# A change to a kernel

A Trainium2 kernel in raw Bass. Each change is traced through the code before it is run; then its result is given, and at the end why.

## The inputs

From the reference program:

~~~python
kernel_name = 'mk_perceiver_d2_seqx_r2_989c77'
~~~

The reference program's inputs, by name, type and shape:

~~~text
x: float32 [1, 512, 512]
ctx_1024: float32 [1, 8192, 512]
L0_xattn_W_Q: float32 [512, 512]
L0_xattn_b_Q: float32 [512]
L0_xattn_W_K: float32 [512, 512]
L0_xattn_b_K: float32 [512]
L0_xattn_W_V: float32 [512, 512]
L0_xattn_b_V: float32 [512]
L0_xattn_W_O: float32 [512, 512]
L0_xattn_b_O: float32 [512]
L0_attn_W_in: float32 [512, 512]
L0_attn_Kx: float32 [256, 1, 3]
L0_attn_Kz: float32 [256, 1, 3]
L0_attn_W_xproj: float32 [48, 256]
L0_attn_W_dt: float32 [256, 32]
L0_attn_b_dt: float32 [256]
L0_attn_A_log: float32 [256, 8]
L0_attn_D: float32 [256]
L0_attn_W_out: float32 [512, 512]
L0_ffn_wg: float32 [512, 8]
L0_ffn_W1: float32 [8, 512, 2048]
L0_ffn_b1: float32 [8, 2048]
L0_ffn_W2: float32 [8, 2048, 512]
L0_ffn_b2: float32 [8, 512]
L1_xattn_in_proj_weight: float32 [1536, 512]
L1_xattn_in_proj_bias: float32 [1536]
L1_xattn_out_w: float32 [512, 512]
L1_xattn_out_b: float32 [512]
L1_attn_Wq: float32 [512, 512]
L1_attn_Wk: float32 [512, 512]
L1_attn_Wv: float32 [512, 512]
L1_attn_Wb: float32 [512, 4]
L1_attn_conv_q: float32 [4, 512]
L1_attn_conv_k: float32 [4, 512]
L1_attn_conv_v: float32 [4, 512]
L1_attn_g_rms: float32 [128]
L1_attn_Wo: float32 [512, 512]
L1_attn_ln_g: float32 [512]
L1_attn_ln_b: float32 [512]
L1_ffn_router_w: float32 [8, 512]
L1_ffn_router_b: float32 [8]
L1_ffn_gate_w: float32 [8, 2048, 512]
L1_ffn_up_w: float32 [8, 2048, 512]
L1_ffn_down_w: float32 [8, 512, 2048]
~~~

## The kernel

This version passes the check below. Parts that the changes do not touch are left out, as marked.

~~~python
from contextlib import ExitStack, contextmanager
import concourse.bass as bass
from concourse import mybir
F32 = mybir.dt.float32
F32R = mybir.dt.float32r
I32 = mybir.dt.int32
U32 = mybir.dt.uint32
ALU = mybir.AluOpType
ACT = mybir.ActivationFunctionType
X = mybir.AxisListType.X
P = 128
TOK, D = 512, 512
TT, KD = TOK // P, D // P
KEYS = 8192
CHUNK = 512
NCHUNK = KEYS // CHUNK
KT = KEYS // P
HEADS, DH = 16, 32
EPS = 1e-5
INNER, DSTATE, DTRANK = 256, 8, 32
DHEADS = 4
CONV = 4
EXPERTS, FF = 8, 2048
CAPACITY = int(TOK / EXPERTS * 1.25) + 1
FT = FF // P
FB = FF // 512
LEVELS = 7
TILES1 = (2 * TOK + EXPERTS * (P - 1)) // P
class Mark:
    def __init__(self, lane, n):
        self.lane, self.n, self.terms = lane, n, list(lane.terms)
class Lane:
    def __init__(self, nc, ctx, name, unit=1):
        self.sem = ctx.enter_context(nc.semaphore(name))
        self.name, self.unit, self.n, self.terms = name, unit, 0, []
    def did(self, instruction):
        instruction.then_inc(self.sem, self.unit)
        self.n += self.unit
        return Mark(self, self.n)
    def now(self, open_steps=0):
        return Mark(self, self.n - open_steps * self.unit)
def wait(engine, *marks):
    for m in marks:
        value = m.n
        for register, per_turn in m.terms:
            value = register * per_turn + value
        engine.wait_ge(m.lane.sem, value)
class Core:
    def __init__(self, nc, ctx):
        self.nc, self.ctx = nc, ctx
        self.pe, self.act, self.dve, self.pool, self.sp = nc.tensor, nc.scalar, nc.vector, nc.gpsimd, nc.sync
        self.engines = [self.pe, self.act, self.dve, self.pool, self.sp]
        self.mm = Lane(nc, ctx, "pe_steps")
        self.ac = Lane(nc, ctx, "act_steps")
        self.ve = Lane(nc, ctx, "dve_steps")
        self.go = Lane(nc, ctx, "pool_steps")
        self.in_ = [Lane(nc, ctx, f"load_{k}", 16) for k in range(8)]
        self.q_in = [Lane(nc, ctx, f"load_q_{k}", 16) for k in range(2)]
        self.v_in = [Lane(nc, ctx, f"load_v_{k}", 16) for k in range(2)]
        self.out = [Lane(nc, ctx, f"store_{k}", 16) for k in range(8)]
        self.used = Lane(nc, ctx, "pieces_used")
        self.bias = Lane(nc, ctx, "load_biases", 16)
        self.lanes = [self.mm, self.ac, self.ve, self.go, self.used, self.bias, *self.q_in, *self.v_in, *self.in_, *self.out]
        self.const = {}
        for lane in self.lanes:
            self.sp.sem_inc(lane.sem, 64)
            lane.n = 64
        self.psum = ctx.enter_context(nc.psum_tensor("psum", [P, 8, 512], F32))
        self.bank = [self.psum[:, b, :] for b in range(8)]
    @contextmanager
    def loop(self, turns, steps):
        before = [lane.n for lane in self.lanes]
        with self.nc.Fori(0, turns) as turn:
            for lane, n in steps.items():
                lane.terms.append((turn, n * lane.unit))
            yield turn
            for lane in steps:
                lane.terms.pop()
        for lane, n in zip(self.lanes, before):
            made = steps.get(lane, 0) * lane.unit
            assert lane.n - n == made, (lane.name, (lane.n - n) // lane.unit, steps.get(lane, 0))
            lane.n = n + turns * made
    def barrier(self):
        for engine in self.engines:
            wait(engine, *[lane.now() for lane in self.lanes])
        self.nc.all_engine_barrier()
    def sb(self, stack, name, shape, dtype=F32):
        return stack.enter_context(self.nc.sbuf_tensor(name, shape, dtype))
def load(c, lane, to, source):
    return lane.did(c.sp.dma_start(to, source))
def split(c, high, low, source):
    m = c.ac.did(c.act.copy(high, source))
    wait(c.dve, m)
    return c.ve.did(c.dve.tensor_tensor(low, source, high.bitcast(F32), ALU.subtract))
def product(c, out, lhs, rhs, start, stop):
    c.pe.matmul(out, lhs[0], rhs[0], start=start, stop=False)
    c.pe.matmul(out, lhs[0], rhs[1], start=False, stop=False)
    return c.pe.matmul(out, lhs[1], rhs[0], start=False, stop=stop)
def project_context(c, A, S):
    with ExitStack() as st:
        raw = c.sb(st, "w_raw", [P, 2, KD, D])
        w = {n: [c.sb(st, f"w{n}_{part}", [P, 2, KD, D], F32R) for part in ("high", "low")] for n in "kv"}
# ... lines 103 to 111 left out
        for n, slot in (("k", 0), ("k", 1), ("v", 0), ("v", 1)):
            wait(c.sp, c.ve.now(1))
            m = load(c, c.in_[slot], raw[:, slot], A["w" + n][slot])
            wait(c.act, m)
# ... lines 116 to 121 left out
        def load_chunk(n, u):
            wait(c.sp, c.go.now())
            load(c, c.in_[4 + u], cx[:], A["ctx"][bass.ds(n * P, P), :].rearrange("p (k n) -> p k n", k=KD))
        def chunk(n, u, has_next=True):
            wait(c.act, c.in_[4 + u].now(), c.mm.now(per_chunk))
            m = c.ac.did(c.act.copy(cparts[:, u, 0], cx[:]))
# ... lines 128 to 130 left out
            for l in range(2):
                for b in range(KD):
# ... lines 133 to 136 left out
                    made = c.mm.did(last)
                    wait(c.act, made, c.out[b].now())
                    high = c.ac.did(c.act.activation(kparts[:, b, 0, :], bank, ACT.Identity, bias=bk[:, l, b:b + 1]))
                    wait(c.dve, high)
                    low = c.ve.did(c.dve.scalar_tensor_tensor(kparts[:, b, 1, :], bank, bk[:, l, b:b + 1], kparts[:, b, 0, :].bitcast(F32), ALU.add, ALU.subtract))
                    wait(c.act, low)
                    for part in range(2):
                        c.out[b].did(c.act.dma_start(S["k"][l, part, b * P:(b + 1) * P, bass.ds(n * CHUNK, CHUNK)], kparts[:, b, part, :].bitcast(F32)))
# ... lines 145 to 147 left out
                for t in range(CHUNK // P):
# ... lines 149 to 152 left out
                    made = c.mm.did(last)
                    wait(c.dve, made)
                    c.ve.did(c.dve.tensor_tensor(vrow[:, l, :, t, :], bank.rearrange("p (h d) -> p h d", h=HEADS), bv[:, l, :].rearrange("p (h d) -> p h d", h=HEADS), ALU.add))
                wait(c.sp, c.ve.now())
                c.out[4 + l].did(c.sp.dma_start(
                    S["v"][l].rearrange("h p t d -> p h (t d)")[:, :, bass.ds(n * (CHUNK // P) * DH, CHUNK // P * DH)],
                    vrow[:, l].rearrange("p h t d -> p h (t d)")))
        load_chunk(0, 0)
        steps = {c.mm: 2 * per_chunk, c.ac: 2 * 9, c.ve: 2 * per_chunk, c.go: 2, c.in_[4]: 1, c.in_[5]: 1,
                 **{c.out[s]: 2 * 2 * 2 for s in range(4)}, c.out[4]: 2, c.out[5]: 2}
# ... lines 163 to 168 left out
def normalize(c, st, x, name):
    xn = c.sb(st, name + "_rows", [P, TT, D])
    xt = c.sb(st, name + "_cols", [P, KD, TOK])
    stats = c.sb(st, name + "_stats", [P, TT, 6])
    mv = c.sb(st, name + "_mv", [P, TT, 2])
    std = c.sb(st, name + "_std", [P, TT, 2])
    for t in range(TT):
        m = c.ve.did(c.dve.bn_stats(stats[:, t, :], x[:, t, :]))
    wait(c.dve, m)
    for t in range(TT):
        m = c.ve.did(c.dve.bn_aggr(mv[:, t, :], stats[:, t, :]))
    wait(c.dve, m)
    m = c.ve.did(c.dve.tensor_scalar(std[:, :, 0], mv[:, :, 1], EPS, None, ALU.add))
    wait(c.act, m)
    m = c.ac.did(c.act.activation(std[:, :, 1], std[:, :, 0], ACT.Sqrt))
    wait(c.dve, m)
    m = c.ve.did(c.dve.reciprocal(std[:, :, 0], std[:, :, 1]))
    wait(c.dve, m)
    for t in range(TT):
        m = c.ve.did(c.dve.tensor_scalar(xn[:, t, :], x[:, t, :], mv[:, t, 0:1], std[:, t, 0:1], ALU.subtract, ALU.mult))
    wait(c.pe, m)
    to_columns(c, xt, xn)
    return xn, xt
def to_columns(c, xt, xn):
    for k in range(KD):
        for t in range(TT):
            last = c.pe.transpose(c.bank[k][:, t * P:(t + 1) * P], xn[:, t, k * P:(k + 1) * P], c.ident[:])
        m = c.mm.did(last)
        wait(c.act, m)
        c.ac.did(c.act.copy(xt[:, k, :], c.bank[k][:]))
def linear_t(c, bank, w, xt, b, kd=KD):
    for k in range(kd):
        last = c.pe.matmul(bank, w[:, k, b * P:(b + 1) * P], xt[:, k, :], start=k == 0, stop=k == kd - 1)
    return c.mm.did(last)
def add_rows(c, x, at, w, bias=None, kd=KD):
    for t in range(TT):
        for k in range(kd):
            last = c.pe.matmul(c.bank[t][:], at[:, k, t * P:(t + 1) * P], w[:, k, :], start=k == 0, stop=k == kd - 1)
        m = c.mm.did(last)
        wait(c.dve, m)
        m = c.ve.did(c.dve.tensor_tensor(x[:, t, :], c.bank[t][:], x[:, t, :], ALU.add))
        if bias is not None:
            wait(c.dve, m)
            c.ve.did(c.dve.tensor_tensor(x[:, t, :], x[:, t, :], bias, ALU.add))
def cross_attention(c, A, S, x, l):
    with ExitStack() as st:
        with ExitStack() as st2:
# ... lines 216 to 224 left out
            for b in range(KD):
# ... lines 226 to 231 left out
                m = c.ve.did(c.dve.tensor_tensor(qparts[:, b, 1, :], qf[:, b, :], qparts[:, b, 0, :].bitcast(F32), ALU.subtract))
                wait(c.sp, m)
                for part in range(2):
                    c.out[7].did(c.sp.dma_start(S["q"][l, part, b * P:(b + 1) * P, :], qparts[:, b, part, :].bitcast(F32)))
            c.barrier()
        KROWS = 3 * DH + 1
        QUADS, PARTS = KT // 4, 4
        PART = KEYS // PARTS
# ... lines 240 to 252 left out
        for s in range(2):
            c.ve.did(c.dve.tensor_copy(ks[s][3 * DH:KROWS, :], c.ones[3 * DH:KROWS, 0:1].to_broadcast([1, KEYS])))
        def load_k(h, s, part):
            for at, which in ((0, 0), (1, 1), (2, 0)):
                c.in_[4 * s + part].did(c.sp.dma_start(ks[s][at * DH:(at + 1) * DH, part * PART:(part + 1) * PART].bitcast(F32),
                                                       S["k"][l, which, bass.ds(h * DH, DH), part * PART:(part + 1) * PART]))
        def load_q(h, s):
            for at, which in ((0, 0), (1, 0), (2, 1)):
                c.q_in[s].did(c.sp.dma_start(qs[s][at * DH:(at + 1) * DH, :].bitcast(F32), S["q"][l, which, bass.ds(h * DH, DH), :]))
        def load_v(h, s):
            c.v_in[s].did(c.sp.dma_start(vs[s][:], S["v"][l].rearrange("h p t d -> (h p) (t d)")[bass.ds(h * P, P), :].rearrange("p (t d) -> p t d", d=DH)))
        def first_pass(s, t, read):
            bank = c.bank[P1_BANK + t % 3]
            if t % (KT // PARTS) == 0:
                wait(c.pe, c.in_[4 * s + t // (KT // PARTS)].now())
            wait(c.pe, read[-3])
            m = c.mm.did(c.pe.matmul(bank[:], ks[s][0:3 * DH, t * P:(t + 1) * P], qs[s][0:3 * DH, :], start=True, stop=True))
            wait(c.dve, m, read[-2])
            if t > 1:
                op = c.dve.tensor_tensor(run_max[:, t % 2, :], bank[:], run_max[:, t % 2, :], ALU.max)
            else:
                op = c.dve.tensor_copy(run_max[:, t % 2, :], bank[:])
            read.append(c.ve.did(op))
        def merge_maxima():
            wait(c.dve, c.ve.now())
            return c.ve.did(c.dve.tensor_tensor(run_max[:, 0, :], run_max[:, 0, :], run_max[:, 1, :], ALU.max))
        def shift_columns(merged):
            wait(c.pe, merged)
            for t in range(TT):
                last = c.pe.transpose(c.bank[P1_BANK][:, t * P:(t + 1) * P], run_max[:, 0, t * P:(t + 1) * P], c.ident[:])
            m = c.mm.did(last)
            wait(c.dve, m)
            return c.ve.did(c.dve.tensor_reduce(col_max[:], c.bank[P1_BANK][:].rearrange("p (t n) -> p t n", t=TT), X, ALU.max))
        def shift_row(s, columns):
            wait(c.pe, columns)
            for t in range(TT):
                last = c.pe.matmul(c.bank[P1_BANK + 1][3 * DH:KROWS, t * P:(t + 1) * P], col_max[:, t:t + 1], c.ident[:], start=True, stop=True)
            m = c.mm.did(last)
            wait(c.dve, m)
            return c.ve.did(c.dve.tensor_scalar(qs[s][3 * DH:KROWS, :], c.bank[P1_BANK + 1][3 * DH:KROWS, :], -1.0, None, ALU.mult))
        def second_pass(s, t, exps):
            wait(c.pe, exps[-3])
            bank = c.bank[(t + s) % 3]
            m = c.mm.did(c.pe.matmul(bank[:], ks[s][:, t * P:(t + 1) * P], qs[s][:], start=True, stop=True))
            wait(c.act, m)
            exps.append(c.ac.did(c.act.activation(pt[:, t % 8, :], bank[:], ACT.Exp)))
        def weigh(s, quad, exp_done, is_v):
            wait(c.pe, exp_done)
            bank = c.bank[OUT_BANK if is_v else SUM_BANK]
            for j in range(4):
                t = 4 * quad + j
                lhs = vs[s][:, t, :] if is_v else c.ones[:, 0:DH]
                last = c.pe.matmul(bank[j * DH:(j + 1) * DH, :], lhs, pt[:, t % 8, :], start=quad == 0, stop=quad == QUADS - 1)
            return c.mm.did(last)
        def weigh_last(s, exp_done):
            weigh(s, QUADS - 1, exp_done, True)
            return weigh(s, QUADS - 1, exp_done, False)
        def take_partials(weighed):
            wait(c.dve, weighed)
            c.ve.did(c.dve.tensor_copy(partial[:, 0, :], c.bank[OUT_BANK][:]))
            return c.ve.did(c.dve.tensor_copy(partial[:, 1, :], c.bank[SUM_BANK][:]))
        def finish_head(h, taken):
            wait(c.pe, taken)
            out, sums = c.bank[P1_BANK][:, 0:TT * DH], c.bank[P1_BANK][:, TT * DH:TT * DH + TT]
            for t in range(TT):
                c.pe.matmul(out[:, t * DH:(t + 1) * DH], partial[:, 0, t * P:(t + 1) * P], c.fold[:], start=True, stop=True)
                last = c.pe.matmul(sums[:, t:t + 1], partial[:, 1, t * P:(t + 1) * P], c.fold[:, 0:1], start=True, stop=True)
            m = c.mm.did(last)
            wait(c.dve, m)
            m = c.ve.did(c.dve.reciprocal(total[:], sums))
            wait(c.dve, m)
            return c.ve.did(c.dve.tensor_tensor(rows[:, :, bass.ds(h * DH, DH)], out.rearrange("p (t d) -> p t d", t=TT),
                                                total[:, :, None].to_broadcast([P, TT, DH]), ALU.mult))
        def head(h, s, has_previous=True, has_next=True, loads=True):
            n = 1 - s
            exps = [c.ac.now(1), c.ac.now(), c.ac.now()]
            last_exp = exps[-1]
            read, columns = [], None
            tiles = list(range(KT)) if has_next else []
            wait(c.pe, c.ve.now(), c.v_in[s].now())
            def next_tiles(count):
                for _ in range(min(count, len(tiles))):
                    first_pass(n, tiles.pop(0), read)
            for quad in range(QUADS):
                weighs = exps[-1]
                second_pass(s, 4 * quad, exps)
                if quad == 0:
# ... lines 340 to 343 left out
                    if has_next:
                        wait(c.sp, c.mm.now())
                        load_v(h + 1, n)
                    continue
# ... lines 348 to 357 left out
                if loads and (quad + 1) % (QUADS // PARTS) == 0:
                    wait(c.sp, c.mm.now())
                    load_k(h + 2, s, quad // (QUADS // PARTS))
                    if quad == QUADS - 1:
                        load_q(h + 2, s)
                if quad == 1:
                    if has_previous:
                        wait(c.pe, taken)
                    weigh(s, 0, weighs, True)
                    weigh(s, 0, weighs, False)
                    read += 3 * [finish_head(h - 1, taken) if has_previous else c.ve.now()]
                    if has_next:
                        wait(c.pe, c.q_in[n].now())
                    next_tiles(3)
                    continue
# ... lines 373 to 389 left out
        read = 3 * [c.ve.now()]
        wait(c.pe, c.q_in[0].now(), c.ve.now())
        for t in range(KT):
            first_pass(0, t, read)
        shift_row(0, shift_columns(merge_maxima()))
        head(0, 0, has_previous=False)
        steps = {c.mm: 2 * (KT + KT + 2 * QUADS + 1 + 2), c.ac: 2 * KT, c.ve: 2 * (2 + 2 + KT + 2 + 1),
                 c.v_in[0]: 1, c.v_in[1]: 1, c.q_in[0]: 3, c.q_in[1]: 3, **{lane: 3 for lane in c.in_}}
        PEELED = 4
# ... lines 399 to 404 left out
        finish_head(HEADS - 1, take_partials(weigh_last(1, c.ac.now())))
        wait(c.pe, c.ve.now(), c.bias.now())
        wait(c.dve, c.bias.now())
        to_columns(c, at, rows)
        wait(c.pe, c.ac.now())
        add_rows(c, x, at, wo, bo[:])
        c.barrier()
def silu_conv(c, out, padded, taps, ntap, scratch):
    m = c.ve.did(c.dve.tensor_scalar(scratch, padded[:, 0:TOK], taps[:, 0:1], None, ALU.mult))
    for j in range(1, ntap):
        wait(c.dve, m)
        m = c.ve.did(c.dve.scalar_tensor_tensor(scratch, padded[:, j:j + TOK], taps[:, j:j + 1], scratch, ALU.mult, ALU.add))
    wait(c.act, m)
    return c.ac.did(c.act.activation(out, scratch, ACT.Silu))
def softplus(c, out, v, tmp):
    m = c.ve.did(c.dve.tensor_scalar(tmp, v, -1.0, None, ALU.mult))
    wait(c.dve, m)
    m = c.ve.did(c.dve.tensor_tensor(tmp, v, tmp, ALU.max))
    wait(c.act, m)
    m = c.ac.did(c.act.activation(tmp, tmp, ACT.Exp, scale=-1.0))
    wait(c.act, m)
    m = c.ac.did(c.act.activation(tmp, tmp, ACT.Ln, bias=1.0))
    wait(c.dve, m)
    return c.ve.did(c.dve.scalar_tensor_tensor(out, v, 0.0, tmp, ALU.max, ALU.add))
def selective_scan(c, A, x):
    CB = INNER // P
    with ExitStack() as st:
# ... lines 432 to 451 left out
        ready = m
        wait(c.dve, ready)
        for b in range(KD):
            for edge in (0, TOK + 1):
                c.ve.did(c.dve.memset(padded[:, b, edge:edge + 1], 0.0))
        _, xt = normalize(c, st, x, "ln_s")
        wait(c.pe, ready, c.ac.now())
        for b in range(KD):
            m = linear_t(c, c.bank[b][:], w_in, xt, b)
# ... lines 461 to 467 left out
        for bank, lo, n in ((4, 0, DTRANK), (5, DTRANK, DSTATE), (6, DTRANK + DSTATE, DSTATE)):
# ... lines 469 to 521 left out
        c.barrier()
def route(c, st, A, xt, l, wr, br):
    n = f"route{l}_"
    logits = c.sb(st, n + "logits", [P, TT, EXPERTS])
# ... lines 526 to 557 left out
        last = c.pe.matmul(c.bank[6][:, 0:EXPERTS], c.ones[:], chosen[:, s, :], start=s == 0, stop=s == TT - 1)
    m = c.mm.did(last)
    wait(c.dve, m)
    c.ve.did(c.dve.tensor_copy(count[:], c.bank[6][:, 0:EXPERTS]))
    m = c.ve.did(c.dve.tensor_copy(rank[:], c.bank[5][:, 0:TT * EXPERTS].rearrange("p (t e) -> p t e", t=TT)))
    wait(c.dve, m)
    return rank, count
def expert_tiles(c, st, A, x, xn, pos, gate, l, tiles, expert_of):
    n = f"moe{l}_"
    two = l == 1
    pieces = (3 if two else 2) * FB
    ring = 6 if two else 8
    used = c.used
    piece = c.sb(st, n + "piece", [P, ring, KD, 512])
    sel = c.sb(st, n + "sel", [P, TT, P])
    selw = c.sb(st, n + "selw", [P, TT, P])
    sel2 = c.sb(st, n + "sel2", [P, TT, P])
    selwt = c.sb(st, n + "selwt", [P, TOK])
    slots = c.sb(st, n + "slots", [P, P])
    xg = c.sb(st, n + "xg", [P, KD, P])
    h = c.sb(st, n + "h", [P, FF])
    ht = c.sb(st, n + "ht", [P, FT, P])
    yrow = c.sb(st, n + "yrow", [P, D])
    if not two:
        bias1 = c.sb(st, n + "bias1", [P, FT])
        bias2 = c.sb(st, n + "bias2", [P, D])
    m = c.ve.did(c.dve.tensor_scalar(slots[:], c.iota[:], -float(P), None, ALU.add))
    ve_turn = 1 + TT * (5 if two else 2) + (FB if two else 0) + 1 + TT
    ac_turn = 2 + FB + (FB if two else FT)
    mm_turn = 2 + FB + (0 if two else 0) + 1
    steps = {c.ve: ve_turn, c.ac: ac_turn, c.mm: mm_turn, used: pieces}
    for r in range(ring):
        steps[c.in_[r]] = pieces // ring
    if not two:
        steps[c.bias] = 2
    with c.loop(tiles, steps) as turn:
        expert = expert_of(turn)
        if not two:
            wait(c.sp, c.ac.now(), c.ve.now())
            load(c, c.bias, bias1[:], A[n + "b1"][bass.ds(expert * P, P), :])
            load(c, c.bias, bias2[:], A[n + "b2"][bass.ds(expert * P, P), :])
            biases = c.bias.now()
        arrived = []
        for w in range(pieces):
            slot = w % ring
            wait(c.sp, used.now(ring - 1 - w))
            arrived.append(load(c, c.in_[slot], piece[:, slot], A[n + "w"][bass.ds((expert * pieces + w) * P, P), :].rearrange("p (k n) -> p k n", k=KD)))
        wait(c.dve, c.mm.now(), c.ve.now())
        m = c.ve.did(c.dve.tensor_scalar(slots[:], slots[:], float(P), None, ALU.add))
        wait(c.dve, m)
        for t in range(TT):
            c.ve.did(c.dve.tensor_scalar(sel[:, t, :], slots[:], pos[0][:, t:t + 1], None, ALU.is_equal))
            m = c.ve.did(c.dve.tensor_scalar(selw[:, t, :], slots[:], pos[0][:, t:t + 1], gate[0][:, t:t + 1], ALU.is_equal, ALU.mult))
            if two:
                wait(c.dve, m)
                c.ve.did(c.dve.scalar_tensor_tensor(sel[:, t, :], slots[:], pos[1][:, t:t + 1], sel[:, t, :], ALU.is_equal, ALU.add))
                m = c.ve.did(c.dve.tensor_scalar(sel2[:, t, :], slots[:], pos[1][:, t:t + 1], gate[1][:, t:t + 1], ALU.is_equal, ALU.mult))
                wait(c.dve, m)
                m = c.ve.did(c.dve.tensor_tensor(selw[:, t, :], selw[:, t, :], sel2[:, t, :], ALU.add))
        wait(c.pe, m, c.ac.now())
        for t in range(TT):
            last = c.pe.transpose(c.bank[4][:, t * P:(t + 1) * P], selw[:, t, :], c.ident[:])
        made = c.mm.did(last)
        for k in range(KD):
            for t in range(TT):
                last = c.pe.matmul(c.bank[5][:, k * P:(k + 1) * P], xn[:, t, k * P:(k + 1) * P], sel[:, t, :], start=t == 0, stop=t == TT - 1)
        gathered = c.mm.did(last)
        wait(c.act, gathered)
        m = c.ac.did(c.act.copy(xg[:], c.bank[5][:].rearrange("p (k n) -> p k n", k=KD)))
        wait(c.act, made)
        c.ac.did(c.act.copy(selwt[:], c.bank[4][:]))
        wait(c.pe, m)
        def hidden(fb):
            outs = []
            for which in range(2 if two else 1):
                w = fb * 2 + which if two else fb
                bank = c.bank[2 * (fb % 2) + which]
                wait(c.pe, arrived[w])
                for k in range(KD):
                    last = c.pe.matmul(bank[:], xg[:, k, :], piece[:, w % ring, k, :], start=k == 0, stop=k == KD - 1)
                outs.append(used.did(last))
            wait(c.act, outs[0])
            part = h[:, fb * 512:(fb + 1) * 512]
            if not two:
                return c.ac.did(c.act.copy(part, c.bank[2 * (fb % 2)][:]))
            m = c.ac.did(c.act.activation(part, c.bank[2 * (fb % 2)][:], ACT.Silu))
            wait(c.dve, m, outs[1])
            return c.ve.did(c.dve.tensor_tensor(part, part, c.bank[2 * (fb % 2) + 1][:], ALU.mult))
        def turn_hidden(fb, made):
            wait(c.pe, made)
            bank = c.bank[6 + fb % 2]
            wait(c.pe, c.ac.now(1) if two else c.ac.now(FT // FB + 1))
            for j in range(FT // FB):
                last = c.pe.transpose(bank[:, j * P:(j + 1) * P], h[:, (fb * (FT // FB) + j) * P:(fb * (FT // FB) + j + 1) * P], c.ident[:])
            m = c.mm.did(last)
            wait(c.act, m)
            if two:
                return c.ac.did(c.act.copy(ht[:, fb * 4:(fb + 1) * 4, :], bank[:].rearrange("p (j n) -> p j n", j=4)))
            if fb == 0:
                wait(c.act, biases)
            for j in range(FT // FB):
                f = fb * (FT // FB) + j
                m = c.ac.did(c.act.activation(ht[:, f, :], bank[:, j * P:(j + 1) * P], ACT.Gelu, bias=bias1[:, f:f + 1]))
            return m
        before = None
        for fb in range(FB):
            if fb >= 2:
                wait(c.pe, c.ve.now(1) if two else c.ac.now(0))
            made = hidden(fb)
            if fb:
                turned = turn_hidden(fb - 1, before)
            before = made
        turned = turn_hidden(FB - 1, before)
        wait(c.pe, turned)
        for db in range(FB):
            w = pieces - FB + db
            wait(c.pe, arrived[w])
            for j in range(4):
                f = db * 4 + j
                last = c.pe.matmul(c.bank[5][:], ht[:, f, :], piece[:, w % ring, j, :], start=f == 0, stop=f == FT - 1)
            m = used.did(last)
        wait(c.dve, m)
        if two:
            m = c.ve.did(c.dve.tensor_copy(yrow[:], c.bank[5][:]))
        else:
            wait(c.dve, biases)
            m = c.ve.did(c.dve.tensor_tensor(yrow[:], c.bank[5][:], bias2[:], ALU.add))
        wait(c.pe, m, c.ac.now())
        for t in range(TT):
            last = c.pe.matmul(c.bank[t][:], selwt[:, t * P:(t + 1) * P], yrow[:], start=True, stop=True)
        m = c.mm.did(last)
        wait(c.dve, m)
        for t in range(TT):
            m = c.ve.did(c.dve.tensor_tensor(x[:, t, :], c.bank[t][:], x[:, t, :], ALU.add))
        wait(c.pe, m)
    c.barrier()
def experts_top1(c, A, x):
    with ExitStack() as st:
        wr = c.sb(st, "wr0", [P, KD, EXPERTS])
        br = c.sb(st, "br0", [P, TT, EXPERTS])
        small = c.sb(st, "small0", [P, 6, TT])
        prod = c.sb(st, "prod0", [P, TT, EXPERTS])
        ready = load(c, c.in_[0], wr[:], A["moe0_router"])
        c.ve.did(c.dve.memset(br[:], 0.0))
        xn, xt = normalize(c, st, x, "ln_m0")
        wait(c.pe, ready, c.ac.now())
        logits, best, hot = route(c, st, A, xt, 0, wr, br[:])
        rank, _ = ranks(c, st, 0, hot[:, :, 0, :])
        for t in range(TT):
            m = c.ve.did(c.dve.tensor_scalar(prod[:, t, :], logits[:, t, :], best[:, t, 0:1], None, ALU.subtract))
        wait(c.act, m)
        m = c.ac.did(c.act.activation(prod[:], prod[:], ACT.Exp))
        wait(c.dve, m)
        total, weight, r, e, valid, slot = (small[:, k, :] for k in range(6))
        m = c.ve.did(c.dve.tensor_reduce(total, prod[:], X, ALU.add))
        wait(c.dve, m)
        c.ve.did(c.dve.reciprocal(weight, total))
        m = c.ve.did(c.dve.tensor_tensor(prod[:], hot[:, :, 0, :], rank[:], ALU.mult))
        wait(c.dve, m)
        m = c.ve.did(c.dve.tensor_reduce(r, prod[:], X, ALU.add))
        wait(c.dve, m)
        m = c.ve.did(c.dve.tensor_tensor(prod[:], hot[:, :, 0, :], c.iota[:, None, 0:EXPERTS].to_broadcast([P, TT, EXPERTS]), ALU.mult))
        wait(c.dve, m)
        m = c.ve.did(c.dve.tensor_reduce(e, prod[:], X, ALU.add))
        c.ve.did(c.dve.tensor_scalar(valid, r, float(CAPACITY), None, ALU.is_le))
        wait(c.dve, c.ve.now())
        m = c.ve.did(c.dve.scalar_tensor_tensor(slot, e, float(P), r, ALU.mult, ALU.add))
        wait(c.dve, m)
        m = c.ve.did(c.dve.tensor_tensor(slot, slot, valid, ALU.mult))
        wait(c.dve, m)
        m = c.ve.did(c.dve.tensor_scalar(slot, slot, -1.0, None, ALU.add))
        wait(c.dve, m)
        expert_tiles(c, st, A, x, xn, [slot], [weight], 0, EXPERTS, lambda turn: turn)
def experts_top2(c, A, x):
    with ExitStack() as st:
        wr = c.sb(st, "wr1", [P, KD, EXPERTS])
        br = c.sb(st, "br1", [P, TT, EXPERTS])
        small = c.sb(st, "small1", [P, 5, TT])
        prod = c.sb(st, "prod1", [P, TT, EXPERTS])
        chosen = c.sb(st, "chosen1", [P, TT, EXPERTS])
        tile_of = c.sb(st, "tile_of", [P, 4, EXPERTS])
        owner = c.sb(st, "owner", [1, TILES1, EXPERTS])
        ownerf = c.sb(st, "ownerf", [1, TILES1])
        owneri = c.sb(st, "owneri", [1, TILES1], I32)
        load(c, c.in_[0], wr[:], A["moe1_router"])
        for t in range(TT):
            ready = load(c, c.in_[0], br[:, t, :], A["moe1_router_b"].partition_broadcast(P))
        xn, xt = normalize(c, st, x, "ln_m1")
        wait(c.pe, ready, c.ac.now())
        wait(c.dve, ready)
        logits, best, hot = route(c, st, A, xt, 1, wr, br[:])
        m = c.ve.did(c.dve.tensor_tensor(chosen[:], hot[:, :, 0, :], hot[:, :, 1, :], ALU.add))
        rank, count = ranks(c, st, 1, chosen)
        d, w1, w2, slot1, slot2 = (small[:, k, :] for k in range(5))
        m = c.ve.did(c.dve.tensor_tensor(d, best[:, :, 1], best[:, :, 0], ALU.subtract))
        wait(c.act, m)
# ... lines 754 to 760 left out
        need, end, start, part = (tile_of[:, k, :] for k in range(4))
# ... lines 762 to 774 left out
        for j, slot in ((0, slot1), (1, slot2)):
# ... lines 776 to 786 left out
        m = c.ve.did(c.dve.tensor_copy(owneri[:], ownerf[:]))
        wait(c.sp, m)
        expert_tiles(c, st, A, x, xn, [slot1, slot2], [w1, w2], 1, TILES1,
                     lambda turn: c.sp.value_load(owneri[0:1, bass.ds(turn, 1)], min_val=0, max_val=EXPERTS - 1))
def delta_rule(c, A, x):
    with ExitStack() as st:
# ... lines 793 to 807 left out
        ready = load(c, c.in_[0], ln[:, 1, :], A["d_lnb"].partition_broadcast(P))
        c.ve.did(c.dve.memset(padded[:, :, 0:CONV - 1], 0.0))
        xn, xt = normalize(c, st, x, "ln_d")
        wait(c.pe, ready, c.ac.now())
        wait(c.dve, ready)
        for i in range(3):
            for b in range(DHEADS):
# ... lines 815 to 852 left out
        def four(bank, lhs, rhs):
            for h in range(DHEADS):
                last = c.pe.matmul(bank[:, h * P:(h + 1) * P], lhs(h), rhs(h), start=True, stop=True)
            return c.mm.did(last)
        def four_transposes(bank, of):
            for h in range(DHEADS):
                last = c.pe.transpose(bank[:, h * P:(h + 1) * P], of(h), c.ident[:])
            return c.mm.did(last)
        for t in range(TT):
# ... lines 862 to 867 left out
            m2 = four(c.bank[1], lambda h: k[:, h, at], lambda h: q[:, h, at])
            wait(c.dve, m2)
            c.ve.did(c.dve.tensor_tensor(qk[:, t], heads_of(c.bank[1]), over_heads(c.upto), ALU.mult))
            m2 = four_transposes(c.bank[2], lambda h: v[:, h, at])
            wait(c.act, m2)
            c.ac.did(c.act.copy(flat(vrow[:, t]), c.bank[2][:]))
            m2 = four_transposes(c.bank[3], lambda h: k[:, h, at])
            wait(c.act, m2)
            c.ac.did(c.act.copy(flat(krow[:, t]), c.bank[3][:]))
            wait(c.pe, m)
            m2 = four_transposes(c.bank[4], lambda h: below[:, t, h, :])
            wait(c.dve, m2)
            m = c.ve.did(c.dve.tensor_copy(flat(below_t[:, t]), c.bank[4][:]))
            wait(c.dve, m)
# ... lines 882 to 886 left out
        for level in range(1, LEVELS):
            for t in range(TT):
# ... lines 889 to 897 left out
                m2 = four(c.bank[4 * r + 2], lambda h: prod[:, r, h, :], lambda h: inv_t[:, t, h, :])
                wait(c.dve, m2)
                c.ve.did(c.dve.tensor_tensor(inv[:, t], inv[:, t], heads_of(c.bank[4 * r + 1]), ALU.subtract))
                c.ve.did(c.dve.tensor_tensor(inv_t[:, t], inv_t[:, t], heads_of(c.bank[4 * r + 2]), ALU.subtract))
        c.barrier()
        S = c.sb(st, "d_state", [P, DHEADS, P])
# ... lines 904 to 970 left out
        for which, op in ((0, ALU.mult), (1, ALU.add)):
# ... lines 972 to 976 left out
def perceiver(nc, A, out, stages=range(1, 8)):
    with ExitStack() as ctx:
        c = Core(nc, ctx)
        scratch = {
            "k": nc.dram_tensor("k_parts", [2, 2, D, KEYS], F32, kind="Internal").ap(),
            "v": nc.dram_tensor("v_heads", [2, HEADS, P, KT, DH], F32, kind="Internal").ap(),
            "q": nc.dram_tensor("q_parts", [2, 2, D, TOK], F32, kind="Internal").ap(),
            "heads": nc.dram_tensor("head_outputs", [D, TOK], F32, kind="Internal").ap(),
# ... lines 985 to 989 left out
        c.ident, c.ones, c.iota, c.upto, c.lower, c.level0, c.fold, c.pick = (
            c.const[n] for n in ("ident", "ones", "iota", "upto", "lower", "level0", "fold", "pick"))
# ... lines 992 to 1011 left out
CONST_AT, CONST_COLS = {}, 0
# ... lines 1013 to 1016 left out
def constants(np):
    i, j = np.arange(P)[:, None], np.arange(P)[None, :]
    level = [(i // (2 << n) == j // (2 << n)) & ((i >> n) % 2 == 1) & ((j >> n) % 2 == 0) for n in range(LEVELS)]
    parts = {
        "ident": i == j, "ones": i + j >= 0, "iota": j + 0 * i, "upto": i <= j, "lower": i > j, "level0": level[0],
        "level_t": np.concatenate([m.T for m in level], 1),
        "fold": i % DH == j[:, :DH],
        "pick": np.concatenate([(i == s) & (j >= 0) for s in range(DSTATE)], 1),
    }
    return np.concatenate([parts[n].astype(np.float32) for n in CONST_AT], 1)
def arrange(np, x, ctx_1024, **w):
    def rows(a, k=None):
        return a.reshape(-1, P, a.shape[-1]).transpose(1, 0, 2)
    def column(a):
        return a.reshape(-1, P).T
    ipw, ipb = w["L1_xattn_in_proj_weight"], w["L1_xattn_in_proj_bias"]
    g, u, dn = w["L1_ffn_gate_w"], w["L1_ffn_up_w"], w["L1_ffn_down_w"]
    def in_pieces(a):
        return a.reshape(EXPERTS, KD, P, FB, 512).transpose(0, 3, 2, 1, 4).reshape(EXPERTS, FB, P, KD * 512)
    def out_pieces(a):
        return a.reshape(EXPERTS, FB, 4, P, D).transpose(0, 1, 3, 2, 4).reshape(EXPERTS, FB, P, 4 * D)
    gu = np.stack([in_pieces(g.transpose(0, 2, 1)), in_pieces(u.transpose(0, 2, 1))], 2).reshape(EXPERTS, 2 * FB, P, KD * 512)
    A = {
# ... lines 1040 to 1073 left out
def kernel(**inputs):
    import numpy as np
    import concourse.bacc as bacc
    from concourse.bass_utils import run_bass_kernel_spmd
    arrays = arrange(np, **{k: np.asarray(v) for k, v in inputs.items()})
    nc = bacc.Bacc("TRN2", target_bir_lowering=False, num_devices=1)
    aps = {name: nc.dram_tensor("in_" + name, a.shape, mybir.dt.from_np(a.dtype), kind="ExternalInput").ap() for name, a in arrays.items()}
    out = nc.dram_tensor("out", (TOK, D), F32, kind="ExternalOutput").ap()
    perceiver(nc, aps, out)
    result = run_bass_kernel_spmd(nc, [{"in_" + name: a for name, a in arrays.items()}], core_ids=[0])
    return result.results[0]["out"].reshape(1, TOK, D)
~~~

## The check

Each version is built for the chip and then run in the instruction-level simulator with its race detector on. The run must end, and the outputs must be finite and agree with the reference within bounds. A version can fail by a data race, a semaphore race, a deadlock, NaN or inf, wrong values, a read of memory that it has not written, or a refusal by the build. The simulator fills memory that was never written with NaN and refuses most reads of bytes that still belong to an earlier tile. The race detector takes semaphore waits and drains, with what follows from them, as order. Queue order serves between TensorE's matmuls and transposes, except in the row-tile case below; on another engine it does not order a compute instruction's write after an earlier compute instruction's read, whatever the distance. It also counts as data races, when nothing orders them, two engines on one PSUM bank and 32-partition quadrant, reads included; two matmuls from different row tiles of one tiling mode into one bank and quadrant; and two Pool instructions in which different Q7 cores both read or both write the same 16 partitions, the cores being counted from each operand's start partition. A wait on an engine's compute instruction covers its earlier compute instructions. Most reads of SBUF or PSUM bytes last written under another tensor's name are refused, padding included.

## Change 1, to the kernel above

~~~diff
--- before.py
+++ after.py
@@ -59,8 +59,9 @@
         self.v_in = [Lane(nc, ctx, f"load_v_{k}", 16) for k in range(2)]
         self.out = [Lane(nc, ctx, f"store_{k}", 16) for k in range(8)]
         self.used = Lane(nc, ctx, "pieces_used")
+        self.cut = Lane(nc, ctx, "pieces_split")
         self.bias = Lane(nc, ctx, "load_biases", 16)
-        self.lanes = [self.mm, self.ac, self.ve, self.go, self.used, self.bias, *self.q_in, *self.v_in, *self.in_, *self.out]
+        self.lanes = [self.mm, self.ac, self.ve, self.go, self.used, self.cut, self.bias, *self.q_in, *self.v_in, *self.in_, *self.out]
         self.const = {}
         for lane in self.lanes:
             self.sp.sem_inc(lane.sem, 64)
@@ -566,130 +567,172 @@
     n = f"moe{l}_"
     two = l == 1
     pieces = (3 if two else 2) * FB
-    ring = 6 if two else 8
-    used = c.used
-    piece = c.sb(st, n + "piece", [P, ring, KD, 512])
-    sel = c.sb(st, n + "sel", [P, TT, P])
+    RAW, CUT = (6, 3) if two else (4, 4)
+    AHEAD = 2
+    JB = FT // FB
+    raw = c.sb(st, n + "raw", [P, RAW, KD, 512])
+    cut = c.sb(st, n + "cut", [P, CUT, 2, KD, 512], F32R)
+    xparts = c.sb(st, n + "xparts", [P, 2, TT, D], F32R)
+    sel = c.sb(st, n + "sel", [P, TT, P], F32R)
     selw = c.sb(st, n + "selw", [P, TT, P])
     sel2 = c.sb(st, n + "sel2", [P, TT, P])
     selwt = c.sb(st, n + "selwt", [P, TOK])
     slots = c.sb(st, n + "slots", [P, P])
-    xg = c.sb(st, n + "xg", [P, KD, P])
+    xg = c.sb(st, n + "xg", [P, 2, KD, P], F32R)
     h = c.sb(st, n + "h", [P, FF])
-    ht = c.sb(st, n + "ht", [P, FT, P])
+    ht = c.sb(st, n + "ht", [P, 2, FT, P], F32R)
     yrow = c.sb(st, n + "yrow", [P, D])
     if not two:
         bias1 = c.sb(st, n + "bias1", [P, FT])
         bias2 = c.sb(st, n + "bias2", [P, D])
-    m = c.ve.did(c.dve.tensor_scalar(slots[:], c.iota[:], -float(P), None, ALU.add))
-    ve_turn = 1 + TT * (5 if two else 2) + (FB if two else 0) + 1 + TT
-    ac_turn = 2 + FB + (FB if two else FT)
-    mm_turn = 2 + FB + (0 if two else 0) + 1
-    steps = {c.ve: ve_turn, c.ac: ac_turn, c.mm: mm_turn, used: pieces}
-    for r in range(ring):
-        steps[c.in_[r]] = pieces // ring
-    if not two:
-        steps[c.bias] = 2
-    with c.loop(tiles, steps) as turn:
-        expert = expert_of(turn)
+        act_out = c.sb(st, n + "act_out", [P, 2, JB, P])
+    split(c, xparts[:, 0], xparts[:, 1], xn[:])
+    c.ve.did(c.dve.tensor_copy(slots[:], c.iota[:]))
+    wait(c.dve, c.ve.now())
+    def split_piece(w):
+        turn_loads = pieces // RAW
+        wait(c.act, c.in_[w % RAW].now(turn_loads - (w // RAW + 1)), c.used.now(CUT - AHEAD - 1))
+        m = c.ac.did(c.act.copy(cut[:, w % CUT, 0], raw[:, w % RAW]))
+        wait(c.dve, m)
+        c.cut.did(c.dve.tensor_tensor(cut[:, w % CUT, 1], raw[:, w % RAW], cut[:, w % CUT, 0].bitcast(F32), ALU.subtract))
+    def select(t):
+        m = c.ve.did(c.dve.tensor_scalar(sel[:, t, :], slots[:], pos[0][:, t:t + 1], None, ALU.is_equal))
+        m2 = c.ve.did(c.dve.tensor_scalar(selw[:, t, :], slots[:], pos[0][:, t:t + 1], gate[0][:, t:t + 1], ALU.is_equal, ALU.mult))
+        if two:
+            m3 = c.ve.did(c.dve.tensor_scalar(sel2[:, t, :], slots[:], pos[1][:, t:t + 1], gate[1][:, t:t + 1], ALU.is_equal, ALU.mult))
+            wait(c.dve, m)
+            c.ve.did(c.dve.scalar_tensor_tensor(sel[:, t, :], slots[:], pos[1][:, t:t + 1], sel[:, t, :].bitcast(F32), ALU.is_equal, ALU.add))
+            wait(c.dve, m3)
+            c.ve.did(c.dve.tensor_tensor(selw[:, t, :], selw[:, t, :], sel2[:, t, :], ALU.add))
+    def next_slots():
+        wait(c.dve, c.ve.now())
+        m = c.ve.did(c.dve.tensor_scalar(slots[:], slots[:], float(P), None, ALU.add))
+        wait(c.dve, m)
+    def gather():
+        wait(c.pe, c.ve.now(), c.ac.now())
+        for part in range(2):
+            for k in range(KD):
+                for t in range(TT):
+                    last = c.pe.matmul(c.bank[6 + part][:, k * P:(k + 1) * P], xparts[:, part, t, k * P:(k + 1) * P], sel[:, t, :], start=t == 0, stop=t == TT - 1)
+        m = c.mm.did(last)
+        for part in range(2):
+            wait(c.act, m)
+            m2 = c.ac.did(c.act.copy(xg[:, part], c.bank[6 + part].rearrange("p (k n) -> p k n", k=KD)))
+        return m2
+    for t in range(TT):
+        select(t)
+    for w in range(AHEAD):
+        split_piece(w + pieces)
+    gather()
+    def tile(j, has_next):
+        expert = expert_of(j)
+        room = c.ve.now()
+        gathered = c.ac.now()
         if not two:
             wait(c.sp, c.ac.now(), c.ve.now())
             load(c, c.bias, bias1[:], A[n + "b1"][bass.ds(expert * P, P), :])
             load(c, c.bias, bias2[:], A[n + "b2"][bass.ds(expert * P, P), :])
             biases = c.bias.now()
-        arrived = []
         for w in range(pieces):
-            slot = w % ring
-            wait(c.sp, used.now(ring - 1 - w))
-            arrived.append(load(c, c.in_[slot], piece[:, slot], A[n + "w"][bass.ds((expert * pieces + w) * P, P), :].rearrange("p (k n) -> p k n", k=KD)))
-        wait(c.dve, c.mm.now(), c.ve.now())
-        m = c.ve.did(c.dve.tensor_scalar(slots[:], slots[:], float(P), None, ALU.add))
-        wait(c.dve, m)
+            slot = w % RAW
+            wait(c.sp, c.cut.now(AHEAD - 1 - w + RAW))
+            load(c, c.in_[slot], raw[:, slot], A[n + "w"][bass.ds((expert * pieces + w) * P, P), :].rearrange("p (k n) -> p k n", k=KD))
+        wait(c.pe, room, gathered)
         for t in range(TT):
-            c.ve.did(c.dve.tensor_scalar(sel[:, t, :], slots[:], pos[0][:, t:t + 1], None, ALU.is_equal))
-            m = c.ve.did(c.dve.tensor_scalar(selw[:, t, :], slots[:], pos[0][:, t:t + 1], gate[0][:, t:t + 1], ALU.is_equal, ALU.mult))
-            if two:
-                wait(c.dve, m)
-                c.ve.did(c.dve.scalar_tensor_tensor(sel[:, t, :], slots[:], pos[1][:, t:t + 1], sel[:, t, :], ALU.is_equal, ALU.add))
-                m = c.ve.did(c.dve.tensor_scalar(sel2[:, t, :], slots[:], pos[1][:, t:t + 1], gate[1][:, t:t + 1], ALU.is_equal, ALU.mult))
-                wait(c.dve, m)
-                m = c.ve.did(c.dve.tensor_tensor(selw[:, t, :], selw[:, t, :], sel2[:, t, :], ALU.add))
-        wait(c.pe, m, c.ac.now())
-        for t in range(TT):
-            last = c.pe.transpose(c.bank[4][:, t * P:(t + 1) * P], selw[:, t, :], c.ident[:])
-        made = c.mm.did(last)
-        for k in range(KD):
-            for t in range(TT):
-                last = c.pe.matmul(c.bank[5][:, k * P:(k + 1) * P], xn[:, t, k * P:(k + 1) * P], sel[:, t, :], start=t == 0, stop=t == TT - 1)
-        gathered = c.mm.did(last)
-        wait(c.act, gathered)
-        m = c.ac.did(c.act.copy(xg[:], c.bank[5][:].rearrange("p (k n) -> p k n", k=KD)))
-        wait(c.act, made)
-        c.ac.did(c.act.copy(selwt[:], c.bank[4][:]))
-        wait(c.pe, m)
+            last = c.pe.transpose(c.bank[7][:, t * P:(t + 1) * P], selw[:, t, :], c.ident[:])
+        turned = c.mm.did(last)
+        wait(c.act, turned)
+        weights_turned = c.ac.did(c.act.copy(selwt[:], c.bank[7]))
+        read = {}
+        def piece(w, matmuls):
+            if has_next or w + AHEAD < pieces:
+                split_piece(w + AHEAD)
+            wait(c.pe, c.cut.now(AHEAD if has_next else min(AHEAD, pieces - 1 - w)))
+            return c.used.did(matmuls([cut[:, w % CUT, part] for part in range(2)]))
+        def into_hidden(bank):
+            def matmuls(parts):
+                for k in range(KD):
+                    last = product(c, bank, [xg[:, part, k, :] for part in range(2)], [p[:, k, :] for p in parts], k == 0, k == KD - 1)
+                return last
+            return matmuls
         def hidden(fb):
-            outs = []
-            for which in range(2 if two else 1):
-                w = fb * 2 + which if two else fb
-                bank = c.bank[2 * (fb % 2) + which]
-                wait(c.pe, arrived[w])
-                for k in range(KD):
-                    last = c.pe.matmul(bank[:], xg[:, k, :], piece[:, w % ring, k, :], start=k == 0, stop=k == KD - 1)
-                outs.append(used.did(last))
-            wait(c.act, outs[0])
+            banks = [c.bank[2 * (fb % 2)], c.bank[2 * (fb % 2) + 1]]
             part = h[:, fb * 512:(fb + 1) * 512]
+            if fb >= 2:
+                wait(c.pe, read[fb - 2])
             if not two:
-                return c.ac.did(c.act.copy(part, c.bank[2 * (fb % 2)][:]))
-            m = c.ac.did(c.act.activation(part, c.bank[2 * (fb % 2)][:], ACT.Silu))
-            wait(c.dve, m, outs[1])
-            return c.ve.did(c.dve.tensor_tensor(part, part, c.bank[2 * (fb % 2) + 1][:], ALU.mult))
-        def turn_hidden(fb, made):
-            wait(c.pe, made)
-            bank = c.bank[6 + fb % 2]
-            wait(c.pe, c.ac.now(1) if two else c.ac.now(FT // FB + 1))
-            for j in range(FT // FB):
-                last = c.pe.transpose(bank[:, j * P:(j + 1) * P], h[:, (fb * (FT // FB) + j) * P:(fb * (FT // FB) + j + 1) * P], c.ident[:])
+                m = piece(fb, into_hidden(banks[0]))
+                wait(c.act, m)
+                read[fb] = c.ac.did(c.act.copy(part, banks[0]))
+                return
+            m = piece(2 * fb, into_hidden(banks[0]))
+            m2 = piece(2 * fb + 1, into_hidden(banks[1]))
+            wait(c.act, m)
+            m = c.ac.did(c.act.activation(part, banks[0], ACT.Silu))
+            wait(c.dve, m, m2)
+            read[fb] = c.ve.did(c.dve.tensor_tensor(part, part, banks[1], ALU.mult))
+        def turn_hidden(fb):
+            bank = c.bank[4 + fb % 2]
+            wait(c.pe, read[fb])
+            if fb >= 2:
+                wait(c.pe, read["t", fb - 2])
+            for j in range(JB):
+                last = c.pe.transpose(bank[:, j * P:(j + 1) * P], h[:, (fb * JB + j) * P:(fb * JB + j + 1) * P], c.ident[:])
             m = c.mm.did(last)
             wait(c.act, m)
-            if two:
-                return c.ac.did(c.act.copy(ht[:, fb * 4:(fb + 1) * 4, :], bank[:].rearrange("p (j n) -> p j n", j=4)))
-            if fb == 0:
-                wait(c.act, biases)
-            for j in range(FT // FB):
-                f = fb * (FT // FB) + j
-                m = c.ac.did(c.act.activation(ht[:, f, :], bank[:, j * P:(j + 1) * P], ACT.Gelu, bias=bias1[:, f:f + 1]))
-            return m
-        before = None
+            high, low = (ht[:, part, fb * JB:(fb + 1) * JB, :] for part in range(2))
+            source = bank.rearrange("p (j n) -> p j n", j=JB)
+            if not two:
+                if fb == 0:
+                    wait(c.act, biases)
+                source = act_out[:, fb % 2]
+                for j in range(JB):
+                    m = c.ac.did(c.act.activation(source[:, j, :], bank[:, j * P:(j + 1) * P], ACT.Gelu, bias=bias1[:, fb * JB + j:fb * JB + j + 1]))
+                wait(c.act, m)
+            m = c.ac.did(c.act.copy(high, source))
+            wait(c.dve, m)
+            read["t", fb] = c.ve.did(c.dve.tensor_tensor(low, source, high.bitcast(F32), ALU.subtract))
+        def out_of_hidden(db):
+            def matmuls(parts):
+                for i in range(JB):
+                    f = db * JB + i
+                    last = product(c, c.bank[6], [ht[:, part, f, :] for part in range(2)], [p[:, i, :] for p in parts], f == 0, f == FT - 1)
+                return last
+            return matmuls
+        wait(c.dve, turned)
+        if has_next:
+            next_slots()
         for fb in range(FB):
-            if fb >= 2:
-                wait(c.pe, c.ve.now(1) if two else c.ac.now(0))
-            made = hidden(fb)
+            hidden(fb)
             if fb:
-                turned = turn_hidden(fb - 1, before)
-            before = made
-        turned = turn_hidden(FB - 1, before)
-        wait(c.pe, turned)
+                turn_hidden(fb - 1)
+            if has_next:
+                select(fb)
+        taken = gather() if has_next else c.ac.now()
+        turn_hidden(FB - 1)
+        wait(c.pe, taken, read["t", FB - 1])
         for db in range(FB):
-            w = pieces - FB + db
-            wait(c.pe, arrived[w])
-            for j in range(4):
-                f = db * 4 + j
-                last = c.pe.matmul(c.bank[5][:], ht[:, f, :], piece[:, w % ring, j, :], start=f == 0, stop=f == FT - 1)
-            m = used.did(last)
+            m = piece(pieces - FB + db, out_of_hidden(db))
         wait(c.dve, m)
         if two:
-            m = c.ve.did(c.dve.tensor_copy(yrow[:], c.bank[5][:]))
+            m = c.ve.did(c.dve.tensor_copy(yrow[:], c.bank[6]))
         else:
             wait(c.dve, biases)
-            m = c.ve.did(c.dve.tensor_tensor(yrow[:], c.bank[5][:], bias2[:], ALU.add))
-        wait(c.pe, m, c.ac.now())
+            m = c.ve.did(c.dve.tensor_tensor(yrow[:], c.bank[6], bias2[:], ALU.add))
+        wait(c.pe, m, weights_turned)
         for t in range(TT):
-            last = c.pe.matmul(c.bank[t][:], selwt[:, t * P:(t + 1) * P], yrow[:], start=True, stop=True)
-        m = c.mm.did(last)
-        wait(c.dve, m)
-        for t in range(TT):
-            m = c.ve.did(c.dve.tensor_tensor(x[:, t, :], c.bank[t][:], x[:, t, :], ALU.add))
-        wait(c.pe, m)
+            m = c.mm.did(c.pe.matmul(c.bank[t][:], selwt[:, t * P:(t + 1) * P], yrow[:], start=True, stop=True))
+            wait(c.dve, m)
+            c.ve.did(c.dve.tensor_tensor(x[:, t, :], c.bank[t][:], x[:, t, :], ALU.add))
+    steps = {c.mm: 1 + FB + 1 + TT, c.used: pieces, c.cut: pieces,
+             c.ac: pieces + 1 + 2 + FB + FB * (1 if two else 1 + JB),
+             c.ve: 1 + TT * (5 if two else 2) + (FB if two else 0) + FB + 1 + TT,
+             **{c.in_[r]: pieces // RAW for r in range(RAW)}}
+    if not two:
+        steps[c.bias] = 2
+    with c.loop(tiles - 1, steps) as turn:
+        tile(turn, True)
+    tile(tiles - 1, False)
     c.barrier()
 def experts_top1(c, A, x):
     with ExitStack() as st:
~~~

### Trace

1. The hunks in order.
   - `Core.__init__`: one new semaphore lane `cut` ("pieces_split"), added to `self.lanes`.
   - `expert_tiles` allocations: `piece` becomes `raw` [P,RAW,KD,512] in F32 and `cut` [P,CUT,2,KD,512] in F32R, with (RAW,CUT) = (6,3) when `two`, else (4,4). `xparts`, `xg`, `ht` and `sel` become F32R, the first three with high and low parts. `act_out` is new for the top-1 layer.
   - Prologue: `split` of `xn`, `slots`, `select`, `split_piece(w + pieces)` twice, then `gather` into banks 6 and 7.
   - `tile(j, has_next)`: bias loads, `raw` loads, transposes into bank 7, hidden layers in banks 0 to 3, turned hidden in banks 4 and 5, output in bank 6, combination in banks 0 to 3.
   - `steps` is recomputed, the loop runs `tiles - 1` turns, and the last tile is emitted outside it.

2. Is there space? For `two`, `raw` is 6*8192 = 49152 bytes per partition and `cut` is 3*2*8192 = 49152. `xparts` is 16384, the four selection buffers 8192, `slots` 512, `xg` 4096, `h` 8192, `ht` 16384 and `yrow` 2048, for a total of 154112. For top-1, `raw` plus `cut` is again 98304, and the biases (2112) and `act_out` (4096) bring the total to 160320. Adding `x`, `xn`, `xt` (24576) and the full constant table (2720 columns, 10880 bytes) gives about 195776, against about 208 KiB = 212992 usable. The unprinted routing buffers have shapes of a few dozen columns where they are visible. No overflow is shown. The lanes number 27, under the 256 on the core, of which some are reserved.

3. Do the `steps` counts match the assertion in `loop`? Top-1 with `has_next`:
   - `mm`: 1 transpose group + 4 `turn_hidden` + 1 gather + 4 combinations = 10, and 1+FB+1+TT = 10.
   - `used` and `cut`: 8 each.
   - `ac`: 8 splits + 1 `selwt` + 2 `xg` + 4 copies + 4*(4+1) = 35. The formula gives 8+1+2+4+20 = 35.
   - `ve`: 1 + 4*2 + 0 + 4 + 1 + 4 = 18, as written.
   - Loads: 8//4 = 2 per slot; bias 2.

   For `two`, `ac` is 12+1+2+4+4 = 23 and `ve` is 1+20+4+4+1+4 = 34. Both agree, so the assertion holds.

4. Are the new operands legal? The products take F32R on both sides from `cut`, `xg`, `ht`, `xparts` and `sel`, each written as F32R by ACT or DVE. Each output fits one bank (512 fp32). DVE's `tensor_tensor(low, source, high.bitcast(F32))` in `turn_hidden` has one PSUM input (`bank`) when `two` and none otherwise. The last tile passes a Python integer to `bass.ds`, which is a plain slice. Nothing here is refused.

5. Prologue of the top-1 call, with pieces = 8, RAW = 4, CUT = 4. `split` has ACT read `xn`; ACT had already waited on `to_columns` matmul marks, which follow PE's wait on DVE's last write of `xn`, so it is ordered. DVE then writes `slots`, and `wait(c.dve, c.ve.now())` precedes `select`, covering `pos` and `gate` as well. `sel` and `selw` are written in full before `gather`.

6. `split_piece(8)`: `turn_loads` = 2, slot 8 % 4 = 0, and the argument of `now` is 2 - (8//4 + 1) = -1. `now(-1)` gives `lane.n + 16`, so ACT waits until `in_[0]` has had one more load than was emitted so far. `split_piece(9)` does the same on `in_[1]`. The `used` wait is `now(1)`, which is n-1 and already met. No load of `raw` precedes the loop, so both waits rely on loads that `tile` issues on SP. The design is to have a load issued later on another queue, which is workable only if SP reaches that load without needing an ACT instruction that stands at or behind this wait.

7. Does SP reach it? Call the ACT count before the first `split_piece` a. The two `copy` instructions take it to a+2, and `gather` adds two `xg` copies, making a+4. `tile(turn, True)` then begins:
   `if not two: wait(c.sp, c.ac.now(), c.ve.now())`
   At turn 0 this mark is a+4 + 0*35. The `raw` loads come after it on the same queue:
   `load(c, c.in_[slot], raw[:, slot], ...)`.
   SP therefore waits for a+4. ACT is held before its copy to a+1 by `wait(c.act, c.in_[w % RAW].now(...))`, needing in_[0] at n+16. Only SP's `raw` load in slot 0 supplies that increment, and it stands behind SP's wait. The cycle is closed.

8. Could something else release either side? `in_[0]` is incremented only by DMAs; the router load into `wr` through `in_[0]` was emitted earlier and is already counted in n. The initial `sem_inc` of 64 is counted as `lane.n = 64`. Only SP issues the `raw` loads. The bias loads would use `c.bias`, and they too stand after the wait. ACT's count comes only from its own instructions, with its `copy` behind the wait. PE waits in `gather` on `c.ac.now()`, and DVE waits for the split copy, so neither helps. In the earlier version the same bias wait was harmless: no ACT instruction emitted before it depended on a piece loaded after it.

9. Does the top-2 call have the same cycle? The bias wait is skipped there. SP's first load waits `cut.now(2-1-0+6)` = n-7, long met, and w = 11 needs n+4, the split of piece 5, which the tile performs once piece 3 is computed. That call's load ring closes. The failure belongs to the top-1 layer, which `experts_top1` invokes with `EXPERTS` tiles.

10. Is a race met before the hang in the top-1 prologue? PE's `gather` never begins, since ACT never passes a. DVE stops at the split of piece 8. The writes made before that were covered in step 5. `ranks` reads banks 5 and 6 on DVE, and nobody writes them afterwards before the stop. The insides of `route` and `ranks` are partly left out but unchanged.

11. Weighing: the SP/ACT cycle is certain on every schedule, at the first turn of the first expert loop, and nothing found comes before it. The step counts, operand types and space allow the build itself to proceed unless it detects the cycle. The forecast is that SP stays at the wait before the bias loads and ACT at its wait for `in_[0]`, so the version deadlocks.

Verdict before the run: it deadlocks (chance of passing: 3 in 100).

### Result

The version deadlocked.

~~~text
DeadlockException: Deadlock detected!
simulate(): machine quiescent with 42 timeline(s) still parked — deadlock:
  core 0 I-10594: parked on SemWait { wait: SyncWait { sync_type: semaphore, id: 100, ant_name: Some("pe_steps"), wait_mode: sem_ge_imm, wait_value: Some(3063), wait_reg: None }, receive_overhead_ns: 8 }
  core 0 I-20782: parked on SemWait { wait: SyncWait { sync_type: semaphore, id: 101, ant_name: Some("act_steps"), wait_mode: sem_ge_reg, wait_value: None, wait_reg: Some("SP_tmp_9670") }, receive_overhead_ns: 0 }
  core 0 I-9604: parked on SemWait { wait: SyncWait { sync_type: semaphore, id: 104, ant_name: Some("load_0"), wait_mode: sem_ge_imm, wait_value: Some(656), wait_reg: None }, receive_overhead_ns: 4 }
  core 0 I-9607: parked on SemWait { wait: SyncWait { sync_type: semaphore, id: 101, ant_name: Some("act_steps"), wait_mode: sem_ge_imm, wait_value: Some(1305), wait_reg: None }, receive_overhead_ns: 7 }
  core 0 I-9615: parked on SemWait { wait: SyncWait { sync_type: semaphore, id: 101, ant_name: Some("act_steps"), wait_mode: sem_ge_imm, wait_value: Some(1306), wait_reg: None }, receive_overhead_ns: 29 }
[cut]
~~~

## Trying a fix

Step 7 found it: ACT is parked on `load_0` 656, while SP's register wait on `act_steps` stands before that load. The waits for 1305 and 1306 follow. Raw loads must precede the bias wait; SP then needs another wait, because the router load shares `in_[0]`. The list is cut.

~~~diff
--- before.py
+++ after.py
@@ -622,4 +622,5 @@
     for t in range(TT):
         select(t)
+    wait(c.sp, c.ve.now())
     for w in range(AHEAD):
         split_piece(w + pieces)
@@ -629,13 +630,13 @@
         room = c.ve.now()
         gathered = c.ac.now()
-        if not two:
-            wait(c.sp, c.ac.now(), c.ve.now())
-            load(c, c.bias, bias1[:], A[n + "b1"][bass.ds(expert * P, P), :])
-            load(c, c.bias, bias2[:], A[n + "b2"][bass.ds(expert * P, P), :])
-            biases = c.bias.now()
         for w in range(pieces):
             slot = w % RAW
             wait(c.sp, c.cut.now(AHEAD - 1 - w + RAW))
             load(c, c.in_[slot], raw[:, slot], A[n + "w"][bass.ds((expert * pieces + w) * P, P), :].rearrange("p (k n) -> p k n", k=KD))
+        if not two:
+            wait(c.sp, gathered, room)
+            load(c, c.bias, bias1[:], A[n + "b1"][bass.ds(expert * P, P), :])
+            load(c, c.bias, bias2[:], A[n + "b2"][bass.ds(expert * P, P), :])
+            biases = c.bias.now()
         wait(c.pe, room, gathered)
         for t in range(TT):
~~~

Loads 0 and 1 now precede the bias wait, so ACT can split. The last raw load needs piece 3's split, emitted before `turn_hidden(0)` first waits for `biases`, so no new cycle closes. The prologue wait on `c.ve.now()` needs no piece and orders new `in_[0]` increments after PE's router wait. Step counts and space stay unchanged. What remains is a race or wrong value in the many new buffers that the deadlock hid. Chance of passing: 82 in 100.

The patched version passed the check.

The run confirms that the patched order removes the cycle and shows no race in the buffers behind it; the patched version was not run on a chip. It cures the fault and keeps the change, but the bias loads now stand behind the last `raw` load's wait, and the first `raw` loads behind the selections, in top-2 as well. "Raw loads must precede the bias wait" is too wide: those of slots 0 and 1 suffice. Neither hunk was tested alone.

## Why change 1 failed

The deciding rule comes from the code: a queue stopped at a wait cannot issue the later load that would release it. A chip would hang too, since its engines also wait on these semaphores.

The trace in hindsight. The forecast was right. Step 7 decided it, with step 6 supplying the -1 argument. One phrase in step 9 is false: the split of piece 5 comes "once piece 3 is computed". `piece(3)` calls `split_piece(5)` before its own matmuls, and with CUT = 3 its wait is `c.used.now(0)`, so of the pieces no more than the first three, up to piece 2, need be computed. The conclusion about that ring does not depend on this.

The first result settles that the prologue's forward wait is not released and that the build does not refuse the program first. It stopped at top-1 and so left top-2's ring open; the patched version, which keeps the same `c.cut` wait before each `raw` load, passed.

To carry over. When a prologue consumes loads that a later loop issues, list every wait standing before those loads on the issuing queue. Check that none includes an instruction of the prologue that itself waits for them or stands behind one that does. Before moving such a wait, check what else it ordered, such as an earlier load's increments on the same semaphore.
